# A change to a kernel

A Trainium2 kernel in Tile. Each change is traced through the code before it is run; then its result is given, and at the end why.

## The inputs

From the reference program:

~~~python
kernel_name = 'mk_gnn_resnorm_d2_gnn_r8_920a73'
~~~

The reference program's inputs, by name, type and shape:

~~~text
x: float32 [6250, 160]
src: int32 [200000]
dst: int32 [200000]
edge_attr_10: float32 [200000, 10]
edge_attr_4: float32 [200000, 4]
node_vec1: float32 [6250, 1]
L0_gnn_W1: float32 [64, 64]
L0_gnn_W2: float32 [32, 64]
L0_gnn_W3: float32 [64, 32]
L0_gnn_W4: float32 [32, 32]
L0_gnn_W5: float32 [32, 32]
L0_gnn_Ws: float32 [64, 64]
L0_gnn_Wv: float32 [32, 32]
L1_gnn_W_si0: float32 [64, 64]
L1_gnn_W_si1: float32 [32, 32]
L1_gnn_W_l1_0: float32 [64, 64]
L1_gnn_W_l1_1: float32 [32, 32]
L1_gnn_W_l2_00: float32 [64, 64]
L1_gnn_W_l2_10: float32 [32, 64]
L1_gnn_W_l2_01: float32 [64, 32]
L1_gnn_W_l2_11: float32 [32, 32]
L1_gnn_W_fc1: float32 [10, 100]
L1_gnn_W_fc2: float32 [100, 192]
~~~

## The kernel

This version passes the check below. Parts that the changes do not touch are left out, as marked.

~~~python
import math
from contextlib import ExitStack
import concourse.bass as bass
import concourse.tile as tile
from concourse import bass_isa, mybir
from concourse.bass import ds
from concourse.masks import make_identity
from concourse._compat import with_exitstack
F32 = mybir.dt.float32
BF16 = mybir.dt.bfloat16
I32 = mybir.dt.int32
AF = mybir.ActivationFunctionType
ALU = mybir.AluOpType
AX = mybir.AxisListType
PSUM = bass.MemoryType.PSUM
P = 128
N = 6250
E = 200000
D = 160
M0, M1 = 64, 32
J = 4
CH = P * J
NCH = -(-E // CH)
NB = -(-N // P)
EPS = 1e-5
UNROLL = 4
C0 = 1.0 / math.sqrt(M0 + M1)
C1 = math.sqrt(3.0 / (M0 + 2 * M1))
INV3 = 1.0 / math.sqrt(3.0)
INV6 = 1.0 / math.sqrt(6.0)
LIN_S = 1.0 / math.sqrt(M0)
LIN_V = 1.0 / math.sqrt(M1)
FC_SCALE = math.sqrt(2.0) / math.sqrt(10.0) / math.sqrt(100.0)
L2_SCALE = 0.5 / math.sqrt(M0 + M1) / math.sqrt(16.0)
W = 32
NW = N + W + 2
HALF = 312
NWIN = HALF + 2 * (NCH - HALF)
WIDTHS = ((3, 32), (128, 16), (208, 24), (HALF, 32), (NCH, 24))
GRING = 8
PREPARE = 8
def closing(b):
    f = math.sqrt(min(1.0, P * (b + 1) / N))
    return min(NCH - 1, math.ceil((E * f + 5.0 * math.sqrt(E * f * (1.0 - f))) / CH) - 1)
def windows(c):
    return (c,) if c < HALF else (HALF + 2 * (c - HALF), HALF + 2 * (c - HALF) + 1)
def width(c):
    return next(w for end, w in WIDTHS if c < end)
@with_exitstack
def gnn_kernel(ctx: ExitStack, tc: tile.TileContext, x, src, dst, ea, sh, avec,
# ... lines 51 to 54 left out
    keep = ctx.enter_context(tc.tile_pool(name="keep", bufs=1))
    rel = keep.tile([P, NCH, J], F32, name="rel")
    srcs = keep.tile([P, NCH, J], I32, name="srcs")
    low = keep.tile([1, NWIN + 1], I32, name="low")
    fits = keep.tile([1, 1], I32, name="fits")
    ident = keep.tile([P, P], F32, name="ident")
    iota = keep.tile([P, W], F32, name="iota")
    early = keep.tile([P, 2, J, D], F32, name="early")
    ahead = {}
    with tc.manual_schedule(), tc.tile_pool(name="ends", bufs=1) as ep:
        dsts = ep.tile([P, NCH, J], I32, name="dsts")
        closed = ep.tile([1, NWIN], F32, name="closed")
        wide = ep.tile([1, NWIN], F32, name="wide")
        def fill(row, chunk, end, value):
            if chunk < end:
                nc.vector.memset(row[:, windows(chunk)[0]:windows(end - 1)[-1] + 1], float(value))
        ends = [-1] + [closing(b) for b in range(NB)]
        for b in range(NB):
            fill(closed, ends[b] + 1, ends[b + 1] + 1, P * b)
        for (end, w), begin in zip(WIDTHS, (0,) + tuple(e for e, _ in WIDTHS)):
            fill(wide, begin, end, w)
        nc.scalar.dma_start(srcs, src)
        nc.sync.dma_start(dsts, dst)
# ... lines 78 to 82 left out
        mm = ep.tile([P, 2, NWIN], F32, name="mm")
        halves = [(slice(64 * h, 64 * h + 64), slice(HALF + h, NWIN, 2), slice(HALF, NCH)) for h in range(2)]
        parts = [(slice(0, P), slice(0, HALF), slice(0, HALF))] + halves
        nc.vector.memset(mm[:, :, HALF:NWIN], -2.0 * N)
        for rows, wins, chunks in parts:
            nc.vector.tensor_reduce(mm[rows, 0, wins], rel[rows, chunks, :], AX.X, ALU.max)
            nc.vector.tensor_reduce(mm[rows, 1, wins], rel[rows, chunks, :], AX.X, ALU.min)
            nc.vector.tensor_scalar(mm[rows, 1, wins], mm[rows, 1, wins], -1.0, None, op0=ALU.mult)
        mx = ep.tile([P, 2, NWIN], F32, name="mx")
        nc.gpsimd.partition_all_reduce(mx.rearrange("p a c -> p (a c)"), mm.rearrange("p a c -> p (a c)"),
                                       P, bass_isa.ReduceOp.max)
        ahead[1] = gathered(nc, early[:, 1], srcs, x, 1)
        nc.vector.memset(low, 0)
        lowf = ep.tile([1, NWIN], F32, name="lowf")
        nc.vector.tensor_scalar(lowf, mx[0:1, 1, :], -1.0, 0.0, op0=ALU.mult, op1=ALU.max)
        nc.vector.tensor_scalar(low[:, 0:NWIN], lowf, float(N), None, op0=ALU.min)
        far = ep.tile([1, 4], F32, name="far")
        span = ep.tile([1, NWIN], F32, name="span")
        nc.vector.tensor_add(span, mx[0:1, 0, :], mx[0:1, 1, :])
        nc.vector.tensor_sub(span, span, wide)
        nc.vector.tensor_reduce(far[:, 0:1], span, AX.X, ALU.max)
        nc.vector.tensor_reduce(far[:, 1:3], mx[0:1, :, :], AX.X, ALU.max)
        nc.vector.tensor_add(closed, closed, mx[0:1, 1, :])
        nc.vector.tensor_reduce(far[:, 3:4], closed, AX.X, ALU.max)
        lim = ep.tile([1, 4], F32, name="lim")
        for i, v in enumerate((0, N + 1, 1, 1)):
            nc.vector.memset(lim[:, i:i + 1], float(v))
        nc.vector.tensor_tensor(far, far, lim, op=ALU.is_lt)
        nc.vector.tensor_reduce(fits, far, AX.X, ALU.min)
        for rows, wins, chunks in parts:
            n = chunks.stop - chunks.start
            nc.vector.tensor_tensor(rel[rows, chunks, :], rel[rows, chunks, :],
                                    mx[rows, 1, wins][:, :, None].to_broadcast([rows.stop - rows.start, n, J]),
                                    op=ALU.add)
    go = nc.values_load(fits[0:1, 0:1], min_val=0, max_val=1,
                        skip_runtime_bounds_check_because="a comparison's result")
    with tc.If(go > 0) as both:
        windowed(tc, x, srcs, rel, low, ident, iota, early, ahead, ea, sh, avec, *weights, out)
    with both.Else():
        general(tc, x, srcs, rel, dst, ea, sh, avec, *weights, out)
def gathered(nc, g, srcs, table, c):
    for j in range(J):
        nc.gpsimd.indirect_dma_start(out=g[:, j, :], out_offset=None, in_=table,
                                     in_offset=bass.IndirectOffsetOnAxis(ap=srcs[:, c, j:j + 1], axis=0))
    return g
@with_exitstack
def windowed(ctx: ExitStack, tc: tile.TileContext, x, srcs, rel, low, ident, iota, early, ahead, ea, sh, avec,
# ... lines 130 to 132 left out
    const = ctx.enter_context(tc.tile_pool(name="const", bufs=1))
    dram = ctx.enter_context(tc.tile_pool(name="dram", bufs=1, space=bass.MemoryType.DRAM))
    ytab = dram.tile([N, D], F32, name="ytab")
    btab = dram.tile([N, D], F32, name="btab")
    acc = const.tile([P, 5, NW], F32, name="acc")
    bank = ctx.enter_context(tc.tile_pool(name="bank", bufs=1, space=PSUM)).tile([P, 512], F32, name="bank")
    ring = const.tile([P, 3, J, 4, W], F32, name="S")
    eps = const.tile([P, 1], F32, name="eps")
    nc.vector.memset(eps, EPS)
    zero = const.tile([P, 5], F32, name="zero")
    nc.vector.memset(zero, 0.0)
    a_sb = const.tile([P, NB], F32, name="a_sb")
    wb = const.tile([P, 5, D], F32, name="wb")
    wn = const.tile([P, 2 * D], F32, name="wn")
    wn2 = const.tile([M1, 2 * D], F32, name="wn2")
    wc = const.tile([P, 5, D], F32, name="wc")
    fc1 = const.tile([P, 100], F32, name="fc1")
    fc2 = const.tile([100, 192], F32, name="fc2")
    def clear(k):
        nc.scalar.activation(acc[:, k, :], zero[:, 0:1].to_broadcast([P, NW]), AF.Copy)
    def prepare(wp, wpp):
# ... lines 154 to 159 left out
        wss = wp.tile([M0, M0], F32, name="wss")
        nc.sync.dma_start(wss, ws)
        wvs = wp.tile([M1, M1], F32, name="wvs")
        nc.sync.dma_start(wvs, wv)
        def product(name, wt, right, scale):
            k, m = wt.shape
            n = right.shape[1]
            ts = wp.tile([k, m], F32, name=name + "_t")
            nc.sync.dma_start(ts, wt)
            pp = wpp.tile([P, D], F32, name="ph")[:m, :n]
            nc.tensor.matmul(pp, ts, right, start=True, stop=True)
            r = wp.tile([m, n], F32, name=name + "_s")
            nc.scalar.activation(r, pp, AF.Copy, scale=scale)
            return r
        p1 = product("p1", w1t, wss, C0 * LIN_S)
        p2 = product("p2", w2t, wss, C0 * INV3 * LIN_S)
        p3 = product("p3", w3t, wvs, C1 * INV3 * LIN_V)
        p4 = product("p4", w4t, wvs, C1 * INV3 * LIN_V)
        p5 = product("p5", w5t, wvs, C1 * INV6 * LIN_V)
        def put(k, block, half, w, vec, sign=1.0):
            g, r = block, k
            cols = slice(0, M0) if vec is None else slice(M0 + M1 * vec, M0 + M1 * (vec + 1))
            nc.vector.tensor_scalar(wb[32 * r:32 * r + 32, g, cols], w[32 * half:32 * half + 32, :],
                                    sign, None, op0=ALU.mult)
        for half in range(2):
            put(0, half, half, p1, None)
            for i in range(3):
                put(i + 1, half, half, p3, i)
        for i in range(3):
# ... lines 189 to 191 left out
            put((i + 1) % 3 + 1, 2 + (i + 2) % 3, 0, p5, i, -1.0)
        for o, (w_0, w_1) in enumerate(((wl10, wl11), (wsi0, wsi1))):
            nc.sync.dma_start(wn[0:M0, o * D:o * D + M0], w_0)
            for i in range(2):
# ... lines 196 to 213 left out
    def sums(layer, table, gp, hp):
        with ExitStack() as s:
            wp = s.enter_context(tc.tile_pool(name=f"w{layer}", bufs=2))
            np_ = s.enter_context(tc.tile_pool(name=f"n{layer}", bufs=2))
            if not layer:
                pn = s.enter_context(tc.tile_pool(name="pn", bufs=1, space=PSUM))
                up = s.enter_context(tc.tile_pool(name="up", bufs=1))
            pa = s.enter_context(tc.tile_pool(name=f"pa{layer}", bufs=3 if layer else 4, space=PSUM))
            if layer:
                xp = s.enter_context(tc.tile_pool(name="xp", bufs=1))
                ph_ = s.enter_context(tc.tile_pool(name="ph", bufs=1, space=PSUM))
                pp = s.enter_context(tc.tile_pool(name="pp", bufs=2, space=PSUM))
            s.enter_context(tc.manual_schedule())
            G, S, SH, ET, H, M, PA, AT, RAW = {}, {}, {}, {}, {}, {}, {}, {}, {}
            def load(c):
                if layer or c not in ahead:
                    G[c] = gathered(nc, gp.tile([P, J, D], F32, name="g"), srcs, table, c)
                else:
                    G[c] = ahead.pop(c)
                if c % 4 == 0 and layer:
                    if c % 8:
                        et = xp.tile([P, 2, CH], F32, name="et")
                    else:
                        et = early.rearrange("p a j d -> p (a j d)")
                        et = et[:, :2 * CH].rearrange("p (s e) -> p s e", s=2)
                    ET[c // 4] = et
                    for i in range(2):
                        if c + 4 <= NCH:
                            nc.sync.dma_start(et[64 * i:64 * i + 10, :, :],
                                              ea[:, c * CH:(c + 4) * CH].rearrange("f (s i e) -> f s i e", s=2, i=2)[:, :, i, :])
                        else:
                            for k in range(c + i, NCH, 2):
                                nc.sync.dma_start(et[64 * i:64 * i + 10, (k - c) // 2, :], ea[:, k * CH:(k + 1) * CH])
                if c == 0:
                    attributes(0)
                if c % 32 == 12:
                    attributes(c // 32 + 1)
            def attributes(b):
                n = min(32, NCH - 32 * b)
                if n <= 0:
                    return
                raw = RAW[b] = hp.tile([P, 512], F32, name="raw", bufs=1)
                if n < 32:
                    nc.vector.memset(raw, 0.0)
                for q in range(4):
                    nc.sync.dma_start(raw[32 * q:32 * q + n, :],
                                      sh[32 * b:32 * b + n, 32 * q:32 * q + 32, :].rearrange("c p f -> c (p f)"))
            def turn(b):
                if b in RAW:
                    SH[b] = hp.tile([P, 16, 32], F32, name="sh")
                    nc.vector.transpose(SH[b], RAW.pop(b).rearrange("r (p f) -> r f p", f=16))
            def onehot(c):
                if c == 0:
                    turn(0)
                if c % 32 == 20:
                    turn(c // 32 + 1)
                w = width(c)
                oh = bank[:, :J * W].rearrange("p (j n) -> p j n", n=W)
                nc.vector.tensor_tensor(oh[:, :, :w], iota[:, None, :w].to_broadcast([P, J, w]),
                                        rel[:, c, :, None].to_broadcast([P, J, w]), op=ALU.is_equal)
                S[c] = ring[:, c % 3]
                attr = SH[c // 32][:, :, c % 32].rearrange("p (j k) -> p j k", j=J)
                nc.vector.tensor_tensor(S[c][:, :, :, :w], oh[:, :, None, :w].to_broadcast([P, J, 4, w]),
                                        attr[:, :, :, None].to_broadcast([P, J, 4, w]), op=ALU.mult)
            def hidden(c):
                if c % 2 == 0:
                    ph = H["p"] = ph_.tile([100, 2, CH], F32, name="ph")
                    for i in range(min(2, NCH - c)):
                        g = 64 * i
                        nc.tensor.matmul(ph[:, i, :], fc1[g:g + 10, :], ET[c // 4][g:g + 10, c % 4 // 2, :],
                                         start=True, stop=True)
                H[c] = wp.tile([100, J, P], F32, name="h")
                nc.scalar.activation(H[c], H["p"][:, c % 2, :].rearrange("f (p j) -> f j p", j=J),
                                     AF.Relu, scale=FC_SCALE)
            def message(c):
                m = M[c] = wp.tile([P, J, 320], F32, name="m")
                h = H.pop(c)
                for q in range(0, J, 2):
                    pw = pp.tile([P, 2, 192], F32, name="pw")
# ... lines 293 to 304 left out
            def matmuls(c):
                one = S.pop(c)
                t = M.pop(c) if layer else G[c]
                n = t.shape[2]
                h = P // len(windows(c))
                PA[c] = [pa.tile([P, n + D], F32, name="ab") for w in windows(c)]
                for j in range(J):
                    for i, ab in enumerate(PA[c]):
                        nc.tensor.matmul(ab[:, :n], one[h * i:h * i + h, j, :, :], t[h * i:h * i + h, j, :],
                                         start=(j == 0), stop=(j == J - 1), skip_group_check=True)
                del G[c]
            def add(c):
                for w, ab in zip(windows(c), PA.pop(c)):
                    if w % 8 == 0:
                        n = min(8, NWIN - w)
                        _, AT[w // 8] = nc.values_load_multi_w_load_instructions(
                            low[0:1, w:w + n], engines=[mybir.EngineType.DVE], min_val=0, max_val=N,
                            skip_runtime_bounds_check_because="clamped on chip")
                    n = D * (layer + 1)
                    tr = ab[:, n:].rearrange("p (b f) -> p b f", f=W)
                    blocks = ab[:, :n].rearrange("p (l b f) -> p l b f", b=5, f=32)
                    if layer:
                        nc.vector.transpose(tr, blocks[:, 1])
                        nc.vector.transpose(tr[0:32], blocks[0:32, 0])
                    else:
                        nc.vector.transpose(tr, blocks[:, 0])
                    v = acc[:, :, ds(AT[w // 8][w % 8], width(c))]
                    nc.vector.tensor_tensor(v, v, tr[:, :, :width(c)], op=ALU.add)
            T = {}
            def rows(b):
                return min(P, N - b * P)
            def projected(name, pool, weights, b):
                r = rows(b)
                po = T[name, b] = pool.tile([P, D], F32, name=name)
                for g in range(5):
                    lhs = acc[:, g, b * P:b * P + r]
                    nc.tensor.matmul(po[:r], lhs, weights[:, g, :], start=(g == 0), stop=(g == 4))
            def deviation(b):
                r = rows(b)
                sd = T["sd", b] = np_.tile([P, 1], F32, name="sd")
                nc.scalar.activation(sd[:r], T["mv", b][:r, 1:2], AF.Sqrt, bias=eps[:r])
            def moments(b, z):
                r = rows(b)
                stats = np_.tile([P, 6], F32, name="stats")
                nc.vector.bn_stats(stats[:r], z[:r])
                mv = T["mv", b] = np_.tile([P, 2], F32, name="mv")
                nc.vector.bn_aggr(mv[:r], stats[:r])
            def normed(name, b):
                r = rows(b)
                rs = np_.tile([P, 1], F32, name="rs")
                nc.vector.reciprocal(rs[:r], T.pop(("sd", b))[:r])
                o = T[name, b] = T.pop(("z", b))
                nc.vector.tensor_scalar(o[:r], o[:r], T.pop(("mv", b))[:r, 0:1], rs[:r],
                                        op0=ALU.subtract, op1=ALU.mult)
            def rows_of(name, table, b):
                k = 2 if layer else 4
                if b % k == 0:
                    n = min(k, N // P - b)
                    some = T[name + "s", b // k] = np_.tile([P, k, D], F32, name=name)
                    if n > 0:
                        nc.sync.dma_start(some[:, :n, :], table[b * P:(b + n) * P, :].rearrange("(t p) d -> p t d", p=P))
                    else:
                        nc.sync.dma_start(some[:rows(b), 0, :], table[b * P:b * P + rows(b), :])
                T[name, b] = T[name + "s", b // k][:, b % k, :]
            def fetch(b):
                rows_of("xt", x, b)
            def project(b):
                projected("ph", pn, wb, b)
            def rectify(b):
                r = rows(b)
                rl = T["rl", b] = np_.tile([P, D], F32, name="rl")
                nc.scalar.activation(rl[:r], T.pop(("ph", b))[:r], AF.Relu)
                nc.scalar.activation(acc[:, :, b * P:b * P + r], zero[:, :, None].to_broadcast([P, 5, r]), AF.Copy)
            def residual(b):
                r = rows(b)
                z = T["z", b] = np_.tile([P, D], F32, name="z")
                nc.vector.scalar_tensor_tensor(z[:r], T.pop(("xt", b))[:r], 2.0, T.pop(("rl", b))[:r],
                                               op0=ALU.mult, op1=ALU.add)
                moments(b, z)
            def turned(b):
                r = rows(b)
                x1 = T["x1", b]
                xp = T["xp", b] = pn.tile([P, 2, P], F32, name="xp")
                nc.tensor.transpose(xp[:, 0, :r], x1[:r, 0:P], ident[:r, :r])
                nc.tensor.transpose(xp[:M1, 1, :r], x1[:r, P:D], ident[:r, :r])
            def kept(b):
                r = rows(b)
                xp = T.pop(("xp", b))
                xT = T["xT", b] = np_.tile([P, 2, P], F32, name="xT")
                nc.scalar.activation(xT[:, 0, :r], xp[:, 0, :r], AF.Copy)
                nc.scalar.activation(xT[:M1, 1, :r], xp[:M1, 1, :r], AF.Copy)
            def linear(b):
                r = rows(b)
                xT = T.pop(("xT", b))
                pl = T["pl", b] = pn.tile([P, 2 * D], F32, name="pl")
                nc.tensor.matmul(pl[:r], xT[:, 0, :r], wn, start=True, stop=False)
                nc.tensor.matmul(pl[:r], xT[:M1, 1, :r], wn2, start=False, stop=True)
            def written(b):
                r = rows(b)
                pl = T.pop(("pl", b))
                y = np_.tile([P, D], F32, name="y")
                nc.scalar.activation(y[:r], pl[:r, 0:D], AF.Copy, scale=a_sb[:r, b:b + 1])
                nc.scalar.dma_start(ytab[b * P:b * P + r, :], y[:r])
                base = np_.tile([P, D], F32, name="base")
                nc.vector.scalar_tensor_tensor(base[:r], pl[:r, D:2 * D], a_sb[:r, b:b + 1], T.pop(("x1", b))[:r],
                                               op0=ALU.mult, op1=ALU.add)
                nc.sync.dma_start(btab[b * P:b * P + r, :], base[:r])
            def fetch_base(b):
                rows_of("base", btab, b)
            def project_last(b):
                r = rows(b)
                po = T["po", b] = bank[:, J * W:J * W + D]
                for g in range(5):
                    lhs = acc[:, g, b * P:b * P + r]
                    nc.tensor.matmul(po[:r], lhs, wc[:, g, :], start=(g == 0), stop=(g == 4))
            def residual_last(b):
                r = rows(b)
                z = T["z", b] = np_.tile([P, D], F32, name="z")
                nc.vector.scalar_tensor_tensor(z[:r], T.pop(("po", b))[:r], a_sb[:r, b:b + 1],
                                               T.pop(("base", b))[:r], op0=ALU.mult, op1=ALU.add)
                moments(b, z)
            def sent(b):
                normed("o", b)
                nc.sync.dma_start(out[b * P:b * P + rows(b), :], T.pop(("o", b))[:rows(b)])
            if layer:
                stages = [(load, 0), (onehot, 1), (hidden, 1), (add, 4), (message, 2), (matmuls, 3)]
                parts = [(fetch_base, 3), (project_last, 5), (residual_last, 6), (deviation, 7), (sent, 8)]
            else:
                stages = [(load, 0), (onehot, 1), (add, lambda c: 5 if c < HALF else 3), (matmuls, 2)]
                parts = [(fetch, 4), (project, 6), (rectify, 7), (residual, 8), (deviation, 9),
                         (lambda b: normed("x1", b), 10), (turned, 11), (kept, 12), (linear, 13), (written, 14)]
            for t in range(NCH + 15):
                for f, lag in stages:
                    for c in range(max(0, t - 5), min(NCH, t + 1)):
                        if t - c == (lag(c) if callable(lag) else lag):
                            f(c)
                for f, lag in parts:
                    for b in range(NB):
                        if closing(b) == t - lag:
                            f(b)
                if not layer and t < 5:
                    clear(t)
                if not layer and t == PREPARE:
                    prepare(up, pn)
    with tc.tile_pool(name="g", bufs=GRING) as gp, tc.tile_pool(name="sh", bufs=2) as hp:
        sums(0, x, gp, hp)
        sums(1, ytab, gp, hp)
@with_exitstack
def general(ctx: ExitStack, tc: tile.TileContext, x, srcs, rel, dst, ea, sh, avec,
# ... lines 454 to 456 left out
    const = ctx.enter_context(tc.tile_pool(name="any_const", bufs=1))
    dram = ctx.enter_context(tc.tile_pool(name="any_dram", bufs=1, space=bass.MemoryType.DRAM))
    ytab = dram.tile([N, D], F32, name="ytab")
    dsts = rel.bitcast(I32)
    nc.sync.dma_start(dsts, dst)
    a_sb = const.tile([P, NB], F32, name="a_sb")
    nc.sync.dma_start(a_sb, avec)
    ident = const.tile([P, P], F32, name="ident")
    make_identity(nc, ident)
    iota = const.tile([P, P], F32, name="iota")
    nc.gpsimd.iota(iota, pattern=[[1, P]], base=0, channel_multiplier=0,
                   allow_small_or_imprecise_dtypes=True)
    blk = const.tile([P, NB], F32, name="blk")
    nc.gpsimd.iota(blk, pattern=[[P, NB]], base=0, channel_multiplier=0,
                   allow_small_or_imprecise_dtypes=True)
    zl = const.tile([P, P], BF16, name="zl")
    nc.vector.memset(zl, 0.0)
    zr = const.tile([P, 512], BF16, name="zr")
    nc.vector.memset(zr, 0.0)
    eps = const.tile([P, 1], F32, name="eps")
    nc.vector.memset(eps, EPS)
    bnd = const.tile([1, 2, NB], I32, name="bnd")
    with tc.tile_pool(name="any_rng", bufs=1) as rp, tc.tile_pool(name="any_rngp", bufs=1, space=PSUM) as rpp:
        dstf = rp.tile([P, NCH, J], F32, name="dstf")
        nc.vector.tensor_copy(dstf, dsts)
        mm = rp.tile([P, 2, NCH], F32, name="mm")
        nc.vector.tensor_reduce(mm[:, 0, :], dstf, AX.X, ALU.max)
        nc.vector.tensor_reduce(mm[:, 1, :], dstf, AX.X, ALU.min)
        nc.vector.tensor_scalar(mm[:, 1, :], mm[:, 1, :], -1.0, None, op0=ALU.mult)
        mx = rp.tile([P, 2, NCH], F32, name="mx")
        nc.gpsimd.partition_all_reduce(mx.rearrange("p a c -> p (a c)"), mm.rearrange("p a c -> p (a c)"),
                                       P, bass_isa.ReduceOp.max)
        ends = rp.tile([P, 2], F32, name="ends")
        nc.gpsimd.iota(ends[:, 0:1], pattern=[[0, 1]], base=0, channel_multiplier=P,
                       allow_small_or_imprecise_dtypes=True)
        nc.vector.tensor_scalar(ends[:, 1:2], ends[:, 0:1], -1.0, float(-P), op0=ALU.mult, op1=ALU.add)
        cs = rp.tile([P, 2, NCH], F32, name="cs")
        nc.gpsimd.iota(cs[:, 0, :], pattern=[[1, NCH]], base=1, channel_multiplier=0,
                       allow_small_or_imprecise_dtypes=True)
        nc.vector.tensor_scalar(cs[:, 1, :], cs[:, 0, :], -1.0, float(NCH + 1), op0=ALU.mult, op1=ALU.add)
        t = rp.tile([P, NCH], F32, name="t")
        nc.vector.tensor_scalar(t, mx[:, 1, :], ends[:, 1:2], None, op0=ALU.is_gt)
        touch = rp.tile([P, NCH], F32, name="touch")
        nc.vector.scalar_tensor_tensor(touch, mx[:, 0, :], ends[:, 0:1], t, op0=ALU.is_ge, op1=ALU.mult)
        nc.vector.tensor_mul(cs, cs, touch[:, None, :].to_broadcast([P, 2, NCH]))
        far = rp.tile([P, 2], F32, name="far")
        nc.vector.tensor_reduce(far, cs, AX.X, ALU.max)
        st = rp.tile([P, 2], F32, name="st")
        nc.vector.tensor_scalar(st[:, 0:1], far[:, 1:2], -1.0, float(NCH), op0=ALU.mult, op1=ALU.add)
        nc.vector.tensor_sub(st[:, 1:2], far[:, 0:1], st[:, 0:1])
        nc.vector.tensor_scalar(st[:, 1:2], st[:, 1:2], 0.0, None, op0=ALU.max)
        nc.vector.tensor_scalar(st[:, 0:1], st[:, 0:1], float(NCH - 1), None, op0=ALU.min)
        for i in range(2):
            pt = rpp.tile([1, P], F32, name="pt")
            nc.tensor.transpose(pt, st[:, i:i + 1], ident)
            nc.vector.tensor_copy(bnd[:, i, :], pt[:, :NB])
    wb = const.tile([P, 5, D], F32, name="wb")
    nc.vector.memset(wb, 0.0)
    wn = const.tile([P, 2 * D], F32, name="wn")
    nc.vector.memset(wn, 0.0)
    wn2 = const.tile([M1, 2 * D], F32, name="wn2")
    nc.vector.memset(wn2, 0.0)
    wc = const.tile([P, 4, D], F32, name="wc")
    nc.vector.memset(wc, 0.0)
    fc1 = const.tile([10, 100], F32, name="fc1")
    nc.scalar.dma_start(fc1, wfc1)
    fc2 = const.tile([100, 192], F32, name="fc2")
    nc.scalar.dma_start(fc2, wfc2)
    with tc.tile_pool(name="any_wp", bufs=1) as wp, tc.tile_pool(name="any_wpp", bufs=2, space=PSUM) as wpp:
        wss = wp.tile([M0, M0], F32, name="wss")
        nc.sync.dma_start(wss, ws)
        wvs = wp.tile([M1, M1], F32, name="wvs")
        nc.sync.dma_start(wvs, wv)
        def product(name, wt, right, scale):
            k, m = wt.shape
            n = right.shape[1]
            ts = wp.tile([k, m], F32, name=name + "_t")
            nc.sync.dma_start(ts, wt)
            pp = wpp.tile([m, n], F32, name="pp")
            nc.tensor.matmul(pp, ts, right, start=True, stop=True)
            r = wp.tile([m, n], F32, name=name + "_s")
            nc.scalar.activation(r, pp, AF.Copy, scale=scale)
            return r
        p1 = product("p1", w1t, wss, C0 * LIN_S)
        p2 = product("p2", w2t, wss, C0 * INV3 * LIN_S)
        p3 = product("p3", w3t, wvs, C1 * INV3 * LIN_V)
        p4 = product("p4", w4t, wvs, C1 * INV3 * LIN_V)
        p5 = product("p5", w5t, wvs, C1 * INV6 * LIN_V)
        def put(k, block, half, w, vec, sign=1.0):
            g, r = divmod(5 * k + block, 4)
            cols = slice(0, M0) if vec is None else slice(M0 + M1 * vec, M0 + M1 * (vec + 1))
            nc.vector.tensor_scalar(wb[32 * r:32 * r + 32, g, cols], w[32 * half:32 * half + 32, :],
                                    sign, None, op0=ALU.mult)
        for half in range(2):
            put(0, half, half, p1, None)
            for i in range(3):
                put(i + 1, half, half, p3, i)
        for i in range(3):
# ... lines 555 to 557 left out
            put((i + 1) % 3 + 1, 2 + (i + 2) % 3, 0, p5, i, -1.0)
        for o, (w_0, w_1) in enumerate(((wl10, wl11), (wsi0, wsi1))):
            nc.sync.dma_start(wn[0:M0, o * D:o * D + M0], w_0)
            for i in range(2):
# ... lines 562 to 567 left out
        def place(block, half, w, vec):
            g, r = divmod(block, 4)
            cols = slice(0, M0) if vec is None else slice(M0 + M1 * vec, M0 + M1 * (vec + 1))
            nc.scalar.dma_start(wc[32 * r:32 * r + 32, g, cols], w[32 * half:32 * half + 32, :])
        for half in range(2):
            place(half, half, w00, None)
            for i, blocks in enumerate(((6, 7), (8, 10), (11, 12))):
                place(blocks[half], half, w01, i)
        for i, block in enumerate((5, 9, 13)):
            place(2 + i, 0, w11, i)
            place(block, 0, w10, None)
        for g in range(4):
            rows = P if g < 3 else M0
            nc.vector.tensor_scalar(wc[:rows, g, :], wc[:rows, g, :], L2_SCALE, None, op0=ALU.mult)
        for block in (5, 9, 13):
# ... lines 583 to 585 left out
    base = const.tile([P, NB, D], F32, name="base")
    def sums(layer, table, acc):
        width = acc.shape[2]
        banks = -(-width // 512)
        with ExitStack() as s:
            pipe_pool = s.enter_context(tc.tile_pool(name=f"any_pipe{layer}", bufs=1))
            work = s.enter_context(tc.tile_pool(name=f"any_work{layer}", bufs=3))
            ps_acc = s.enter_context(tc.tile_pool(name=f"any_psa{layer}", bufs=1, space=PSUM))
            ps_w = s.enter_context(tc.tile_pool(name=f"any_psw{layer}", bufs=2, space=PSUM)) if layer else None
            with tc.For_i(0, NB, 1) as b:
# ... lines 596 to 599 left out
                ids = work.tile([P, P], F32, name="ids", bufs=1)
                first = work.tile([P, 1], F32, name="first", bufs=1)
                nc.vector.tensor_copy(first, blk[:, ds(b, 1)])
                nc.vector.tensor_scalar(ids, iota, first, None, op0=ALU.add)
                ps = ps_acc.tile([P, banks, 512], F32, name="ps")
                for k in range(banks):
                    nc.tensor.matmul(ps[:, k, :], zl, zr, start=True, stop=False, skip_group_check=True)
                def chunk(i):
                    return nc.s_assert_within(lo + i, 0, NCH - 1,
                                              skip_runtime_bounds_check_because="lo + n is at most NCH")
                def load(pipe, i):
                    c = chunk(i)
                    idx = pipe.intermediate_tile([P, J], I32, name="idx")
                    nc.gpsimd.tensor_copy(idx, srcs[:, ds(c, 1), :].rearrange("p a j -> p (a j)"))
                    g = [pipe.intermediate_tile([P, D], F32, name=f"g{j}") for j in range(J)]
                    for j in range(J):
                        nc.gpsimd.indirect_dma_start(
                            out=g[j], out_offset=None, in_=table,
                            in_offset=bass.IndirectOffsetOnAxis(ap=idx[:, j:j + 1], axis=0))
                    s4 = pipe.intermediate_tile([P, J, 4], F32, name="s4")
                    nc.sync.dma_start(s4.rearrange("p j k -> p (j k)"),
                                      sh[ds(c, 1), :, :].rearrange("c p f -> p (c f)"))
                    r = (idx, s4, *g)
                    if layer:
                        et = pipe.intermediate_tile([10, CH], F32, name="et")
                        nc.sync.dma_start(et, ea[:, ds(c * CH, CH)])
                        r = (et,) + r
                    return r
                def compute(pipe, i, r):
                    c = chunk(i)
                    if layer:
                        et, *r = r
                    idx, s4, *g = r
                    df = work.tile([P, J], F32, name="df")
                    nc.vector.tensor_copy(df, dsts[:, ds(c, 1), :].rearrange("p a j -> p (a j)"))
                    if layer:
                        ph = ps_w.tile([100, CH], F32, name="ph")
                        nc.tensor.matmul(ph, fc1, et, start=True, stop=True)
                        h = work.tile([100, CH], F32, name="h", bufs=2)
                        nc.scalar.activation(h, ph, AF.Relu, scale=FC_SCALE)
                        hv = h.rearrange("f (p j) -> f j p", j=J)
                    for j in range(J):
                        oh = work.tile([P, P], F32, name="oh")
                        nc.vector.tensor_scalar(oh, ids, df[:, j:j + 1], None, op0=ALU.is_equal)
                        os = work.tile([P, 4, P], F32, name="os")
# ... lines 645 to 648 left out
                        if layer:
                            pw = ps_w.tile([P, 192], F32, name="pw")
                            nc.tensor.matmul(pw, hv[:, j, :], fc2, start=True, stop=True)
                            m = messages(pw, g[j], work)
                            parts = [m[:, 0:160],
                                     m[:, 160:384].rearrange("p (a f) -> p a f", f=32)[:, 0:5:2, :],
                                     m[:, 224:320],
                                     m[:, 160:384].rearrange("p (a f) -> p a f", f=32)[:, 2:7:2, :]]
                            outs = [ps[:, 0, 0:160]] + [ps[:, 0, 160 + 96 * k:256 + 96 * k] for k in range(3)]
                        else:
                            parts = [g[j]] * 4
                            outs = [ps[:, k // 2, (k % 2) * D:(k % 2) * D + D] for k in range(4)]
                        for k in range(4):
                            nc.tensor.matmul(outs[k], os[:, k, :], parts[k], start=False, stop=False,
                                             skip_group_check=True)
                tc.For_i_pipelined([load, compute], 0, n, pool=pipe_pool, unroll=UNROLL)
# ... lines 665 to 671 left out
    def messages(pw, y, work):
        m = work.tile([P, 384], F32, name="m")
        blocks = m[:, 160:384].rearrange("p (a f) -> p a f", f=32)
        y1 = y[:, M0:].rearrange("p (d u) -> p d u", d=3)
        nc.vector.tensor_mul(m[:, 0:64], pw[:, 0:64], y[:, 0:64])
        nc.vector.tensor_mul(m[:, 64:160].rearrange("p (d u) -> p d u", d=3), y1,
                             pw[:, None, 128:160].to_broadcast([P, 3, 32]))
        nc.vector.tensor_mul(blocks[:, 2:5:2, :], pw[:, 64:128].rearrange("p (a f) -> p a f", a=2),
                             y[:, 0:64].rearrange("p (a f) -> p a f", a=2))
        nc.vector.tensor_mul(blocks[:, 0:7:3, :], y1, pw[:, None, 160:192].to_broadcast([P, 3, 32]))
        return m
    def norm(o, z, rows, pool):
        stats = pool.tile([P, 6], F32, name="stats")
        nc.vector.bn_stats(stats[:rows], z)
        mv = pool.tile([P, 2], F32, name="mv")
        nc.vector.bn_aggr(mv[:rows], stats[:rows])
        sd = pool.tile([P, 1], F32, name="sd")
        nc.scalar.activation(sd[:rows], mv[:rows, 1:2], AF.Sqrt, bias=eps[:rows])
        rs = pool.tile([P, 1], F32, name="rs")
        nc.vector.reciprocal(rs[:rows], sd[:rows])
        nc.vector.tensor_scalar(o, z, mv[:rows, 0:1], rs[:rows], op0=ALU.subtract, op1=ALU.mult)
    with tc.tile_pool(name="any_acc0p", bufs=1) as ap0:
        acc = ap0.tile([P, NB, 4 * D], F32, name="acc0")
        sums(0, x, acc)
        with tc.tile_pool(name="any_n0", bufs=3) as np_, tc.tile_pool(name="any_n0t", bufs=1, space=PSUM) as pt, \
                tc.tile_pool(name="any_n0m", bufs=2, space=PSUM) as pm:
            for b in range(NB):
                r = min(P, N - b * P)
                xt = np_.tile([P, D], F32, name="xt")
                nc.sync.dma_start(xt[:r], x[b * P:b * P + r, :])
                tp = pt.tile([P, 5, P], F32, name="tp")
                for g in range(5):
                    nc.tensor.transpose(tp[:, g, :], acc[:, b, g * P:(g + 1) * P], ident)
                at = np_.tile([P, 5, P], F32, name="at")
                nc.vector.tensor_copy(at[:, 0:2, :], tp[:, 0:2, :])
                nc.scalar.activation(at[:, 2:5, :], tp[:, 2:5, :], AF.Copy)
                ph = pm.tile([P, D], F32, name="ph")
                for g in range(5):
                    nc.tensor.matmul(ph, at[:, g, :], wb[:, g, :], start=(g == 0), stop=(g == 4))
                rl = np_.tile([P, D], F32, name="rl")
                nc.scalar.activation(rl, ph, AF.Relu)
                z = np_.tile([P, D], F32, name="z")
                nc.vector.scalar_tensor_tensor(z[:r], xt[:r], 2.0, rl[:r], op0=ALU.mult, op1=ALU.add)
                x1 = np_.tile([P, D], F32, name="x1")
                norm(x1[:r], z[:r], r, np_)
                xp = pt.tile([P, 2, P], F32, name="xp")
                nc.tensor.transpose(xp[:, 0, :r], x1[:r, 0:P], ident[:r, :r])
                nc.tensor.transpose(xp[:M1, 1, :r], x1[:r, P:D], ident[:r, :r])
                xT = np_.tile([P, 2, P], F32, name="xT")
                nc.scalar.activation(xT[:, 0, :r], xp[:, 0, :r], AF.Copy)
                nc.vector.tensor_copy(xT[:M1, 1, :r], xp[:M1, 1, :r])
                pl = pm.tile([P, 2 * D], F32, name="pl")
                nc.tensor.matmul(pl[:r], xT[:, 0, :r], wn, start=True, stop=False)
                nc.tensor.matmul(pl[:r], xT[:M1, 1, :r], wn2, start=False, stop=True)
                y = np_.tile([P, D], F32, name="y")
# ... lines 727 to 730 left out
    with tc.tile_pool(name="any_acc1p", bufs=1) as ap1:
        acc = ap1.tile([P, NB, 448], F32, name="acc1")
        sums(1, ytab, acc)
        with tc.tile_pool(name="any_n1", bufs=3) as np_, tc.tile_pool(name="any_n1t", bufs=2, space=PSUM) as pt, \
                tc.tile_pool(name="any_n1m", bufs=2, space=PSUM) as pm:
            for b in range(NB):
                r = min(P, N - b * P)
                tp = pt.tile([P, 4, P], F32, name="tp")
                at = np_.tile([P, 4, P], F32, name="at")
# ... lines 740 to 745 left out
                po = pm.tile([P, D], F32, name="po")
# ... lines 747 to 749 left out
                z = np_.tile([P, D], F32, name="z")
                nc.vector.scalar_tensor_tensor(z[:r], po[:r], a_sb[:r, b:b + 1], base[:r, b, :],
                                               op0=ALU.mult, op1=ALU.add)
                o = np_.tile([P, D], F32, name="o")
                norm(o[:r], z[:r], r, np_)
                nc.sync.dma_start(out[b * P:b * P + r, :], o[:r])
def kernel(**inputs):
# ... lines 757 to 760 left out
    ep = NCH * CH
    def by_component(v):
        return np.concatenate([v[:, :M0], v[:, M0:].reshape(N, M1, 3).transpose(0, 2, 1).reshape(N, 3 * M1)], 1)
    def padded(v, rows, value=0):
        return np.concatenate([v, np.full((rows - v.shape[0],) + v.shape[1:], value, v.dtype)], 0)
    def ends(v, value):
        return padded(v, ep, value).reshape(NCH, P, J).transpose(1, 0, 2)
    arrays = {
# ... lines 769 to 777 left out
    for name, key in (("ws", "L0_gnn_Ws"), ("wv", "L0_gnn_Wv"), ("wsi0", "L1_gnn_W_si0"), ("wsi1", "L1_gnn_W_si1"),
                      ("wl10", "L1_gnn_W_l1_0"), ("wl11", "L1_gnn_W_l1_1"), ("w00", "L1_gnn_W_l2_00"),
                      ("w10", "L1_gnn_W_l2_10"), ("w01", "L1_gnn_W_l2_01"), ("w11", "L1_gnn_W_l2_11"),
                      ("wfc1", "L1_gnn_W_fc1"), ("wfc2", "L1_gnn_W_fc2")):
# ... lines 782 to 784 left out
    args = [nc.dram_tensor(f"in_{k}", v.shape, mybir.dt.from_np(v.dtype), kind="ExternalInput").ap()
            for k, v in arrays.items()]
    args.append(nc.dram_tensor("out_0", (N, D), F32, kind="ExternalOutput").ap())
# ... lines 788 to 793 left out
~~~

## The check

Each version is built for the chip and then run in the instruction-level simulator with its race detector on. The run must end, and the outputs must be finite and agree with the reference within bounds. A version can fail by a data race, a semaphore race, a deadlock, NaN or inf, wrong values, a read of memory that it has not written, or a refusal by the build. The simulator fills memory that was never written with NaN and refuses most reads of bytes that still belong to an earlier tile. Tile gives a tile its slot at its first write; tiles of one tag take their slots in the order in which the code first writes them, while other ready work may be reordered; a deadlock over slots is found when the kernel is built.

## Change 1, to the kernel above

~~~diff
--- before.py
+++ after.py
@@ -39,9 +39,37 @@
 WIDTHS = ((3, 32), (128, 16), (208, 24), (HALF, 32), (NCH, 24))
 GRING = 8
 PREPARE = 8
+def expected(node, sign):
+    f = math.sqrt(min(1.0, node / N))
+    return (E * f + sign * 5.0 * math.sqrt(E * f * (1.0 - f))) / CH
+def opening(b):
+    return max(0, math.floor(expected(P * b, -1.0)))
 def closing(b):
-    f = math.sqrt(min(1.0, P * (b + 1) / N))
-    return min(NCH - 1, math.ceil((E * f + 5.0 * math.sqrt(E * f * (1.0 - f))) / CH) - 1)
+    return min(NCH - 1, math.ceil(expected(P * (b + 1), 1.0)) - 1)
+def interleaved():
+    units, groups = HALF // 8, list(range(HALF, NCH, 4))
+    order = []
+    for u in range(units):
+        order += range(8 * u, 8 * u + 8)
+        while len(groups) > 3 and (17 - (len(groups) - 3) + 1) * units <= (u + 1) * 18:
+            order += range(groups[0], min(groups.pop(0) + 4, NCH))
+    for g in groups:
+        order += range(g, min(g + 4, NCH))
+    return order
+ORDER = interleaved()
+POS = {c: i for i, c in enumerate(ORDER)}
+LATE = next(b for b in range(NB) if opening(b) >= HALF)
+def closings():
+    last = -3
+    at = {}
+    for i, b in sorted((max(POS[c] for c in range(opening(b), closing(b) + 1)), b) for b in range(NB)):
+        last = at[b] = max(i, last + 3)
+    return at
+CLOSE = closings()
+def floor_of(c):
+    done = [b for b in range(NB) if CLOSE[b] < POS[c]]
+    near = [b for b in done if (b >= LATE) == (c >= HALF)] or [b for b in done if b < LATE]
+    return P * (max(near) + 1) if near else 0
 def windows(c):
     return (c,) if c < HALF else (HALF + 2 * (c - HALF), HALF + 2 * (c - HALF) + 1)
 def width(c):
@@ -68,9 +96,11 @@
         def fill(row, chunk, end, value):
             if chunk < end:
                 nc.vector.memset(row[:, windows(chunk)[0]:windows(end - 1)[-1] + 1], float(value))
-        ends = [-1] + [closing(b) for b in range(NB)]
-        for b in range(NB):
-            fill(closed, ends[b] + 1, ends[b + 1] + 1, P * b)
+        begin = 0
+        for c in range(1, NCH + 1):
+            if c == NCH or floor_of(c) != floor_of(begin):
+                fill(closed, begin, c, floor_of(begin))
+                begin = c
         for (end, w), begin in zip(WIDTHS, (0,) + tuple(e for e, _ in WIDTHS)):
             fill(wide, begin, end, w)
         nc.scalar.dma_start(srcs, src)
@@ -96,16 +126,17 @@
         lowf = ep.tile([1, NWIN], F32, name="lowf")
         nc.vector.tensor_scalar(lowf, mx[0:1, 1, :], -1.0, 0.0, op0=ALU.mult, op1=ALU.max)
         nc.vector.tensor_scalar(low[:, 0:NWIN], lowf, float(N), None, op0=ALU.min)
-        far = ep.tile([1, 4], F32, name="far")
+        far = ep.tile([1, 5], F32, name="far")
         span = ep.tile([1, NWIN], F32, name="span")
         nc.vector.tensor_add(span, mx[0:1, 0, :], mx[0:1, 1, :])
         nc.vector.tensor_sub(span, span, wide)
         nc.vector.tensor_reduce(far[:, 0:1], span, AX.X, ALU.max)
-        nc.vector.tensor_reduce(far[:, 1:3], mx[0:1, :, :], AX.X, ALU.max)
+        for i, row in enumerate((mx[0:1, 0, 0:HALF], mx[0:1, 0, HALF:NWIN], mx[0:1, 1, :])):
+            nc.vector.tensor_reduce(far[:, i + 1:i + 2], row, AX.X, ALU.max)
         nc.vector.tensor_add(closed, closed, mx[0:1, 1, :])
-        nc.vector.tensor_reduce(far[:, 3:4], closed, AX.X, ALU.max)
-        lim = ep.tile([1, 4], F32, name="lim")
-        for i, v in enumerate((0, N + 1, 1, 1)):
+        nc.vector.tensor_reduce(far[:, 4:5], closed, AX.X, ALU.max)
+        lim = ep.tile([1, 5], F32, name="lim")
+        for i, v in enumerate((0, P * LATE, N + 1, 1, 1)):
             nc.vector.memset(lim[:, i:i + 1], float(v))
         nc.vector.tensor_tensor(far, far, lim, op=ALU.is_lt)
         nc.vector.tensor_reduce(fits, far, AX.X, ALU.min)
@@ -231,7 +262,7 @@
                 else:
                     G[c] = ahead.pop(c)
                 if c % 4 == 0 and layer:
-                    if c % 8:
+                    if POS[c] % 8 >= 4:
                         et = xp.tile([P, 2, CH], F32, name="et")
                     else:
                         et = early.rearrange("p a j d -> p (a j d)")
@@ -244,35 +275,36 @@
                         else:
                             for k in range(c + i, NCH, 2):
                                 nc.sync.dma_start(et[64 * i:64 * i + 10, (k - c) // 2, :], ea[:, k * CH:(k + 1) * CH])
-                if c == 0:
-                    attributes(0)
-                if c % 32 == 12:
-                    attributes(c // 32 + 1)
-            def attributes(b):
-                n = min(32, NCH - 32 * b)
-                if n <= 0:
-                    return
-                raw = RAW[b] = hp.tile([P, 512], F32, name="raw", bufs=1)
+                for first, n in GROUPS:
+                    if fetched[first] == POS[c]:
+                        attributes(first, n)
+            GROUPS = sorted(((a, min(32, end - a)) for begin, end in ((0, HALF), (HALF, NCH))
+                             for a in range(begin, end, 32)), key=lambda g: POS[g[0]])
+            fetched, last = {}, -2
+            for first, n in GROUPS:
+                fetched[first] = max(0, POS[first] - 8, last + 2)
+                last = POS[first]
+            def group(c):
+                return c - (c - (c >= HALF) * HALF) % 32
+            def attributes(first, n):
+                raw = RAW[first] = hp.tile([P, 512], F32, name="raw")
                 if n < 32:
                     nc.vector.memset(raw, 0.0)
                 for q in range(4):
                     nc.sync.dma_start(raw[32 * q:32 * q + n, :],
-                                      sh[32 * b:32 * b + n, 32 * q:32 * q + 32, :].rearrange("c p f -> c (p f)"))
-            def turn(b):
-                if b in RAW:
-                    SH[b] = hp.tile([P, 16, 32], F32, name="sh")
-                    nc.vector.transpose(SH[b], RAW.pop(b).rearrange("r (p f) -> r f p", f=16))
+                                      sh[first:first + n, 32 * q:32 * q + 32, :].rearrange("c p f -> c (p f)"))
+            def turn(first):
+                sht = SH[first] = hp.tile([P, 16, 32], F32, name="sh1" if first >= HALF else "sh0")
+                nc.vector.transpose(sht, RAW.pop(first).rearrange("r (p f) -> r f p", f=16))
             def onehot(c):
-                if c == 0:
-                    turn(0)
-                if c % 32 == 20:
-                    turn(c // 32 + 1)
+                if group(c) == c:
+                    turn(c)
                 w = width(c)
                 oh = bank[:, :J * W].rearrange("p (j n) -> p j n", n=W)
                 nc.vector.tensor_tensor(oh[:, :, :w], iota[:, None, :w].to_broadcast([P, J, w]),
                                         rel[:, c, :, None].to_broadcast([P, J, w]), op=ALU.is_equal)
-                S[c] = ring[:, c % 3]
-                attr = SH[c // 32][:, :, c % 32].rearrange("p (j k) -> p j k", j=J)
+                S[c] = ring[:, POS[c] % 3]
+                attr = SH[group(c)][:, :, c - group(c)].rearrange("p (j k) -> p j k", j=J)
                 nc.vector.tensor_tensor(S[c][:, :, :, :w], oh[:, :, None, :w].to_broadcast([P, J, 4, w]),
                                         attr[:, :, :, None].to_broadcast([P, J, 4, w]), op=ALU.mult)
             def hidden(c):
@@ -357,15 +389,8 @@
                 nc.vector.tensor_scalar(o[:r], o[:r], T.pop(("mv", b))[:r, 0:1], rs[:r],
                                         op0=ALU.subtract, op1=ALU.mult)
             def rows_of(name, table, b):
-                k = 2 if layer else 4
-                if b % k == 0:
-                    n = min(k, N // P - b)
-                    some = T[name + "s", b // k] = np_.tile([P, k, D], F32, name=name)
-                    if n > 0:
-                        nc.sync.dma_start(some[:, :n, :], table[b * P:(b + n) * P, :].rearrange("(t p) d -> p t d", p=P))
-                    else:
-                        nc.sync.dma_start(some[:rows(b), 0, :], table[b * P:b * P + rows(b), :])
-                T[name, b] = T[name + "s", b // k][:, b % k, :]
+                t = T[name, b] = np_.tile([P, D], F32, name=name)
+                nc.sync.dma_start(t[:rows(b)], table[b * P:b * P + rows(b), :])
             def fetch(b):
                 rows_of("xt", x, b)
             def project(b):
@@ -430,23 +455,23 @@
                 stages = [(load, 0), (onehot, 1), (hidden, 1), (add, 4), (message, 2), (matmuls, 3)]
                 parts = [(fetch_base, 3), (project_last, 5), (residual_last, 6), (deviation, 7), (sent, 8)]
             else:
-                stages = [(load, 0), (onehot, 1), (add, lambda c: 5 if c < HALF else 3), (matmuls, 2)]
+                stages = [(load, 0), (onehot, 1), (add, 3), (matmuls, 2)]
                 parts = [(fetch, 4), (project, 6), (rectify, 7), (residual, 8), (deviation, 9),
                          (lambda b: normed("x1", b), 10), (turned, 11), (kept, 12), (linear, 13), (written, 14)]
-            for t in range(NCH + 15):
+            for t in range(max(CLOSE.values()) + 16):
                 for f, lag in stages:
-                    for c in range(max(0, t - 5), min(NCH, t + 1)):
-                        if t - c == (lag(c) if callable(lag) else lag):
-                            f(c)
-                for f, lag in parts:
+                    if 0 <= t - lag < NCH:
+                        f(ORDER[t - lag])
+                for f, lag in reversed(parts):
                     for b in range(NB):
-                        if closing(b) == t - lag:
+                        if CLOSE[b] == t - lag:
                             f(b)
-                if not layer and t < 5:
-                    clear(t)
+                if not layer:
+                    for k in range(2 * t, min(2 * t + 2, 5)):
+                        clear(k)
                 if not layer and t == PREPARE:
                     prepare(up, pn)
-    with tc.tile_pool(name="g", bufs=GRING) as gp, tc.tile_pool(name="sh", bufs=2) as hp:
+    with tc.tile_pool(name="g", bufs=GRING) as gp, tc.tile_pool(name="sh", bufs=1) as hp:
         sums(0, x, gp, hp)
         sums(1, ytab, gp, hp)
 @with_exitstack
~~~

### Trace

1. Hunk by hunk.
   - Constants: adds `expected`, `opening`, `interleaved`, `ORDER`, `POS`, `LATE`, `CLOSE`, `floor_of`.
   - `closed` row: filled from `floor_of(c)` instead of block ends.
   - `far`/`lim`: four columns become five.
   - `load`: `et` buffer choice goes by `POS[c] % 8`; attribute fetches go by `fetched`.
   - `attributes`/`turn`/`onehot`: groups of 32 chunks per half, tags `raw`, `sh0`, `sh1` with pool bufs 1, ring slot `POS[c] % 3`.
   - `rows_of`: one [P, D] tile per block.
   - Loop: `add` lag 3 in layer 0, parts reversed, two clears per trip, blocks driven by `CLOSE`.

2. Is `ORDER` a permutation of 391 chunks? NCH = 391, units = 39, and the groups start at 312, 316, ..., 388, which is 20. The first group enters when 39 <= 18(u+1), at u=2, so POS[312] = 24. The 17th enters when 663 <= 18(u+1), at u=36. `groups[0]` is evaluated before `groups.pop(0)`, so each range is right. Three groups follow the units: 380, 384, 388..390. Total 312 + 79 = 391, and POS[311] = 379.

3. Blocks and closings. `opening(31)`: (159359 - 900)/512 gives 309; `opening(32)`: (161909 - 878)/512 gives 314. So LATE = 32. `closing(0)` = 57, hence CLOSE[0] = 69. Block 32 covers 314..322; POS[322] = 66. Block 29 ends at chunk 307 (375). Blocks 30 and 31 both reach chunk 311 (379), so they get 379 and 382; block 46 gets max(383, 385) = 385; block 47 gets max(387, 388) = 388; block 48 gets max(390, 391) = 391. The loop runs to t = 406, past 391 + 14 and past the last `add` at 394.

4. Can a chunk add into a block that was already projected? Below HALF, `floor_of` gives the floor from done blocks under LATE, and the new column `mx[0:1, 0, 0:HALF]` < P * LATE keeps those chunks out of the late blocks. From HALF up, done late blocks give P * (max + 1), which covers everything lower; otherwise the early done blocks give the floor. The `closed` sum must stay below 1, so min dst >= floor. A window of chunk 311 may overhang block 32 after its closing, but its one-hot is zero there, so it adds 0 to finite data. If the data breaks a bound, `general` runs. The question closes on `far[:, 1:2]` and `far[:, 4:5]`.

5. Do the limits match their columns? The columns are span, early max, late max, -min, closed; limits are 0, P*LATE, N+1, 1, 1. Each output is [1, 1] from a [1, n] row on Vector, the same form as the span reduce. All five columns of both tiles are written before `is_lt`. They match.

6. The fills: `fill(closed, begin, c, ...)` runs over consecutive chunk ranges ending at c = 391, so windows 0..469 are all written. The `begin` reused by the `wide` loop is reassigned by its zip. Lines 78 to 82 are left out; whether they use the removed `ends` cannot be seen.

7. Clears against adds. Trips 0, 1, 2 clear k = 0,1 / 2,3 / 4; at t = 3 the range is empty. The first `add` is at t = 3. All five planes have their clears issued before it, and Tile makes the semaphore for the overlap.

8. Registers from `low`. An early unit has 8 chunks at c%8 == 0 and one window each. A late group has 4 chunks, windows starting at 312 + 8k. Both are contiguous in `ORDER`, so each set of eight values is finished before the next load. The last load is w = 464, n = 6. No two sets interleave.

9. Attributes with one `raw` slot. Groups by position: 0 (0), 312 (24), 32 (36), 64 (76), ..., 128 (156), 344 (192), 160 (196), ..., 288 (352), 376 (360). The tight pair is 344 and 160: fetch of 160 is max(188, 194) = 194, `turn(344)` is at t = 193, `turn(160)` at t = 197. For 376: fetch 354, `turn(288)` at 353. Every fetch position is at or before its own group's position, so `RAW.pop(first)` finds its tile. For n = 24 or 15 the memset writes the rest before the transpose reads it.

10. Does `sh0` or `sh1` deadlock? Each is reused only at the next group of its own half, after all onehots of the previous group. The tag has to follow `name`; layer 0's PSUM supports this, since `pp` and `po` share "ph" and otherwise 9 banks would be asked for. `group(376)` = 376 - 64 % 32 = 376, index 0..14. It closes.

11. Ring and one-hot. Positions 0, 1, 2 are chunks 0, 1, 2 with width 32, so all three slots are written whole before a narrower write leaves columns that matmul reads. Those are stale but finite, and `tr[:, :, :width(c)]` discards them.

12. `et` buffers: every group of four starts at a position that is a multiple of 4, so `POS[c] % 8` alternates 0 and 4. Each buffer is rewritten 8 positions later, after `hidden` of its last pair at start + 3. Pairs in `hidden` stay adjacent. `ahead` holds chunks 0 and 1, still positions 0 and 1. Good.

13. Slots in the parts, with closings at least 3 apart. `z` lives from lag 8 to 14 with bufs 2: the third block allocates at C + 14, exactly when `written` of the first runs. `reversed(parts)` issues `written` first, so its reads of `x1` precede the new first write. `xt` lives 4 to 8, at most two. PSUM `ph` 6 to 7, `xp` 11 to 12, `pl` 13 to 14 each fit one slot. `prepare` uses "ph" at t = 8, before the first `project` at 72. In layer 1 `base` lives 3 to 6 and `po` 5 to 6.

14. PSUM `pa`: at each trip `add` precedes `matmuls`, so at most two tiles are live against 4 and 3 slots. Banks: 1 + 3 + 4 = 8, and 1 + 3 + 2 + 2 = 8. The Trainium skill's PSUM page gives 8 banks per partition, so it just fits and is unchanged. `po` shares its bank with `oh`; its accesses stay within the one tile `bank`, where Tile serializes engines.

15. `rows_of` for block 48 fills 106 rows, and `residual` reads `[:r]` only. `table[6144:6250]` is in bounds. SBUF use shrinks. `btab` is read in layer 1 after all `written` calls.

16. Unseen: parts of `message`, `prepare`, and the inputs, including the padding value of dst. Nothing printed there depends on chunk order.

17. Weighing: the riskiest new accesses are the reused `z` slot at C + 14, closed by `reversed(parts)`, and late chunks added out of order, closed by `floor_of` with the `P * LATE` limit. No fault was found on any traced trip; the forecast is a pass, with the left-out lines as the remaining risk.

Verdict before the run: it passes the check (chance of passing: 86 in 100).

### Result

The version passed the check. It also gave the right result on a Trainium2 chip.

## Why change 1 passed

A near version deadlocked:

~~~text
DeadlockException: Deadlock detected!
Tile z_12264 (needed by I-12265, InstTensorScalarPtr from kernel.py::406) is waiting for a slot of tag 'z' (without tag= or offset=, a tile's tag is its name) of pool 'n0' (bufs=2); all of that tag's slots are held by z_12065, z_12186.
If the tiles on a line above must be live at the same time, raise bufs= for their tag or give some of them another tag.
  line 812, in kernel: with tile.TileContext(nc) as tc:
~~~

From that version to this one:

~~~diff
--- before.py
+++ after.py
@@ -463,10 +463,11 @@
                     if 0 <= t - lag < NCH:
                         f(ORDER[t - lag])
-                for f, lag in parts:
+                for f, lag in reversed(parts):
                     for b in range(NB):
                         if CLOSE[b] == t - lag:
                             f(b)
-                if not layer and t < 5:
-                    clear(t)
+                if not layer:
+                    for k in range(2 * t, min(2 * t + 2, 5)):
+                        clear(k)
                 if not layer and t == PREPARE:
                     prepare(up, pn)
~~~

`z` is where it could most easily have broken. Each `z` is written by `residual` at lag 8 and becomes `x1` through `normed`. `written` reads it last, at lag 14. `closings()` keeps blocks at least 3 trips apart, and some are exactly 3 apart, as with 379, 382 and 385. When three blocks stand at C, C+3 and C+6, the third `residual` and the first `written` both fall in trip C+14, with two slots in pool `n0`. `for f, lag in reversed(parts)` writes `written` first, so the first slot can be released before the third `z` takes it.

The near version had `for f, lag in parts`, which issues `residual` first. Its message fits: `z_12264` waits for tag 'z' (bufs=2), held by `z_12065` and `z_12186`. The waiting `InstTensorScalarPtr` is likely the `scalar_tensor_tensor` in `residual`. The deciding rule, two slots per tag, comes from the message. The order under `manual_schedule` comes from the code.

The same hunk mends a second fault. With `t < 5`, `clear(3)` and `clear(4)` come after the first `add` at trip 3. That would read unwritten planes and then wipe the sum (not run, since the build stopped first). The new loop clears 0,1 / 2,3 / 4 in trips 0 to 2.

The trace in hindsight. Step 13 decided it: it counted `z` from lag 8 to 14, put the third block at C + 14 and named `reversed(parts)`, which is exactly what the near version lacked. Step 7 rightly closed the clears before the first `add` at t = 3. POS[312] = 24, POS[311] = 379, LATE = 32, closings 379, 382, 385 and 391, raw fetches 194 and 354, and 8 PSUM banks in each layer all hold. The pass settles the doubt in step 6 about `ends` in the left-out lines, and step 10's reading that a tag follows `name`, which the message also states. Step 16 rested on left-out lines.

To carry over. When a pipelined, manually scheduled loop changes how closely blocks follow each other, find the trip where a new tile's first write meets the last read of the tile `bufs` places earlier, and check which is issued first. When a stage's lag shrinks, also check that every initialising write still comes before its first use.
